# A change to a kernel

A Trainium2 kernel in raw Bass. Each change is traced through the code before it is run; then its result is given, and at the end why.

## The inputs

The reference program's inputs, by name, type and shape:

~~~text
L0_attn_x: float32 [2, 1024, 512]
L0_attn_Wq: float32 [512, 512]
L0_attn_bq: float32 [512]
L0_attn_Bq: float32 [16, 512]
L0_attn_Aq: float32 [512, 16]
L0_attn_Wk: float32 [512, 512]
L0_attn_bk: float32 [512]
L0_attn_Bk: float32 [16, 512]
L0_attn_Ak: float32 [512, 16]
L0_attn_Wv: float32 [512, 512]
L0_attn_bv: float32 [512]
L0_attn_Bv: float32 [16, 512]
L0_attn_Av: float32 [512, 16]
L0_attn_Wo: float32 [512, 512]
L0_attn_bo: float32 [512]
L0_attn_Bo: float32 [16, 512]
L0_attn_Ao: float32 [512, 16]
L0_ffn_Wg: float32 [512, 8]
L0_ffn_W1: float32 [8, 512, 704]
L0_ffn_W3: float32 [8, 512, 704]
L0_ffn_W2: float32 [8, 704, 512]
L0_ffn_sw1: float32 [512, 704]
L0_ffn_sw3: float32 [512, 704]
L0_ffn_sw2: float32 [704, 512]
~~~

## The kernel

This version passes the check below. Parts that the changes do not touch are left out, as marked.

~~~python
from contextlib import ExitStack
import concourse.bass as bass
from concourse import mybir
F32 = mybir.dt.float32
FR = mybir.dt.float32r
BF16 = mybir.dt.bfloat16
U32 = mybir.dt.uint32
ACT = mybir.ActivationFunctionType
ALU = mybir.AluOpType
AX = mybir.AxisListType
P = 128
B, L, D = 2, 1024, 512
T = B * L
NT = T // P
DC = D // P
HEADS = 16
HD = D // HEADS
HG = P // HD
NG = HEADS // HG
RANK = 16
LORA = 8.0 / RANK
SCALE = float(HD) ** -0.5
HALF = 512
KC = L // P
E = 8
CAP = T // E
F = 704
FC = 6
FTAIL = F - 5 * P
EPS = 1e-5
W_ORDER = (2, 0, 1, 3)
SPLIT = ((0, 0), (0, 1), (1, 0))
class Arena:
    def __init__(self, nc, start, end):
        self.nc, self.at, self.end = nc, start, end
    def __call__(self, name, shape, dt):
        size = mybir.dt.size(dt)
        for n in shape[1:]:
            size *= n
        t = self.nc.alloc_sbuf_tensor_at(name, shape, dt, offset=self.at)
        self.at += (size + 31) // 32 * 32
        assert self.at <= self.end, (name, self.at, self.end)
        return t
class Chain:
    def __init__(self, eng, sem, base=0):
        self.eng, self.sem, self.base, self.k = eng, sem, base, 0
    def __call__(self, ins):
        ins.then_inc(self.sem, 1)
        self.k += 1
        self.eng.wait_ge(self.sem, self.base + self.k)
SUMS_AT = 2
SUMS = 7
ADDS = 2 * (SUMS - 1)
RING = 4
WORK, SCORE = 3, 3
def proj_uses(m):
    return [("proj", m, hf) for hf in range(2)]
def smax_uses(ahead, start=0, stop=HG * HALF // P * 2):
    return [("smax", ahead, hh, qt, n) for hh in range(HG) for qt in range(HALF // P) for n in range(2)][start:stop]
EARLY = 17
LAST_SMAX = smax_uses(1)[-1]
PRO_USES = proj_uses(1) + proj_uses(0) + smax_uses(1) + [("mrow",)] + smax_uses(2, 0, EARLY) + proj_uses(1)
def half_uses(slot, last):
    odd = slot % 2
    plan = [[] for _ in range(KC)]
    if not (last and slot == 3):
        uses = smax_uses(1, EARLY)
        for kc, n in enumerate((3, 3, 3, 3, 3) if odd else (7, 7, 1)):
            plan[kc] += [uses.pop(0) for _ in range(n)]
        plan[5 if odd else 3].append(("mrow",))
    if not (last and slot >= 2):
        uses = smax_uses(2, 0, EARLY)
        for kc, n in zip(range(KC - 4, KC), (0, 3, 7, 7) if odd else (4, 4, 4, 5)):
            plan[kc] += [uses.pop(0) for _ in range(n)]
    if (odd and not last) or slot == 0 or (slot == 2 and not last):
        for kc, use in zip((6, 7) if odd else (0, 1), proj_uses(odd)):
            plan[kc].insert(HG, use)
    return plan
class Half:
    def __init__(self, g, h, last=False):
        self.g, self.h, self.slot, self.last = g, h, h % 4, last
        self.b, self.hf = self.slot // 2, h % 2
        self.first = isinstance(g, int) and g == 0 and h == 0
        self.plan = half_uses(self.slot, last)
        self.uses = [u for kc in self.plan for u in kc]
        self.start = len(PRO_USES) + sum(n_uses(i, last) for i in range(h))
        before = len(PRO_USES) if self.first else n_uses(h + 3, last and h > 0)
        self.before = before
    def halves(self, per, plus=0):
        return self.g * (4 * per) + (self.h * per + plus)
    def units(self, per, plus=0):
        return self.g * (2 * per) + (self.h // 2 * per + plus)
    def number(self, j):
        return self.g * GROUP_USES + (self.start + j)
    def bank_before(self, j):
        if j >= WORK:
            return j - WORK
        return max(k for k in range(self.before) if k % WORK == j) - self.before
    def after(self, kc, hh):
        return self.plan[kc][hh:] if hh == HG - 1 else self.plan[kc][hh:hh + 1]
    def find(self, use):
        return self.uses.index(use)
def n_uses(h, last):
    return sum(len(kc) for kc in half_uses(h % 4, last))
GROUP_USES = sum(n_uses(i, False) for i in range(4))
def all_halves(eng, half, end):
    half(Half(0, 0))
    with eng.Fori(0, NG - 1) as g:
        for h in range(1, 5):
            half(Half(g, h))
    for h in range(1, 4):
        half(Half(NG - 1, h, True))
    end(Half(NG - 1, 4, True))
CONV_BEFORE = {1: ((13, 0),), 2: ((13, 1), (2, 0)), 3: ((13, 2), (2, 1)), 4: ((13, 3), (2, 2)), 5: ((13, 4), (2, 3))}
CONV_OWN = {0: ((13, 5), (2, 4)), 1: ((2, 5),)}
def tail(c):
    return 0 if c < FC - 1 else P - FTAIL
def emit(nc, ctx, x, W, bias, bo, Bm, Am, Wg, W1, W3, W2, sw1, sw3, sw2, out):
    sems = {}
    def sem(name):
        if name not in sems:
            sems[name] = ctx.enter_context(nc.semaphore(name))
        return sems[name]
    bank = [ctx.enter_context(nc.psum_tensor(f"bank{i}", [P, 512], F32))[:] for i in range(8)]
    work, score_bank, ov, dn = bank[0:WORK], bank[WORK:WORK + SCORE], bank[6], bank[7]
    wt_d = nc.dram_tensor("wt_d", [4, 2, P, DC, D], F32).ap()
    v_d = nc.dram_tensor("v_d", [T, D], F32).ap()
    attn_d = nc.dram_tensor("attn_d", [D, T], F32).ap()
    xd_d = nc.dram_tensor("xd_d", [E * CAP, D], F32).ap()
    oe_d = nc.dram_tensor("oe_d", [E * CAP, D], F32).ap()
# ... lines 131 to 135 left out
    xT = [keep(f"xT{s}", [P, DC, T], FR) for s in ("hi", "lo")]
# ... lines 137 to 143 left out
    plane = [[att(f"plane_{m}{s}", [P, L], FR) for s in ("hi", "lo")] for m in "qk"]
    V = [att(f"V{i}", [P, KC, P], F32) for i in range(2)]
    Wsl = att("Wsl", [P, 2, 2, DC, P], FR)
    bcol = att("bcol", [P, 2], F32)
    mx = att("mx", [P, 16, 2], F32)
    nm = att("nm", [P, 16], F32)
    mrow = att("mrow", [16, P], FR)
# ... lines 151 to 204 left out
    def f32(ap):
        return ap.bitcast(F32)
    def cols(i, j):
        return bass.ds(i * 512 + j * P, P)
    def up_cols(wd, c):
        return wd.rearrange("(c p) h -> p c h", p=P)[:, :, c * P:min((c + 1) * P, F)]
    @block.sync
    def _(sp):
        def value(e):
            return e if isinstance(e, int) else sp.snap(e)
# ... lines 215 to 217 left out
        def load_w(n):
            if n >= 2:
                sp.wait_ge(sem("w_mm"), DC * (n - 1))
            sp.dma_start(w_raw[n % 2][:], W[W_ORDER[n]].rearrange("(c p) d -> p c d", p=P)).then_inc(sem(f"w_ld{n % 2}"), 16)
        def load_x(i):
            for j in range(4):
                if i:
                    sp.wait_ge(sem("x_t"), 4 * i + j - 3)
                sp.dma_start(xin[j][:], x_rows[(4 * i + j) * P:(4 * i + j + 1) * P, :]).then_inc(sem(f"x_ld{j}"), 16)
# ... lines 227 to 236 left out
        def load_slot(c):
            for m in range(2):
                for s in range(2):
                    sp.dma_start(f32(Wsl[:, m, s]), wt_d[m, s][:, :, bass.ds(c, P)]).then_inc(sem("slot_ld"), 16)
                sp.dma_start(bcol[:, m:m + 1],
                             bias[m][bass.ds(c, P)].rearrange("(p o) -> p o", o=1)).then_inc(sem("slot_ld"), 16)
        def load_v(b, c):
            sp.dma_start(V[b][:], v_rows[:, b * KC:(b + 1) * KC, bass.ds(c, P)]).then_inc(sem(f"v_ld{b}"), 16)
        def stack(b, m, need, ph=None):
            dst, parts, name = ((Qs[b], (0, 1, 0), f"q_stack{ph}"), (Ks[b], (0, 0, 1), "k_stack"))[m]
            part = slice(0, L) if m else slice(ph * HALF, (ph + 1) * HALF)
            sp.wait_ge(sem("wk_done"), need)
            for hh in range(HG):
                for r, s in enumerate(parts):
                    sp.dma_start(f32(dst[32 * r:32 * r + 32, hh, part]),
                                 f32(plane[m][s][32 * hh:32 * hh + 32, part])).then_inc(sem(name), 16)
        def put_mrow(b, hf, need):
            sp.wait_ge(sem("wk_done"), need)
            for hh in range(HG):
                sp.dma_start(f32(Qs[b][96:97, hh, hf * HALF:(hf + 1) * HALF]),
                             f32(mrow[4 * hh:4 * hh + 4, :])).then_inc(sem("mrow_ld"), 16)
        for i in range(2):
            for s in range(2):
                sp.wait_ge(sem(f"w_st{i}_{s}"), 16 * 4)
        load_slot(0)
        stack(0, 1, 2)
        for ph in range(2):
            stack(0, 0, 3 + ph, ph)
        for i in range(2):
            sp.wait_ge(sem(f"v_st{i}"), 16 * NT // 2)
        load_v(0, 0)
        put_mrow(0, 0, PRO_USES.index(("mrow",)) + 1)
        for i in range(2):
            for s in range(2):
                sp.wait_ge(sem(f"w_st{i}_{s}"), 16 * 6)
        def half(v):
            if ("proj", 0, 1) in v.uses:
                nb = 1 - v.b
                stack(nb, 1, value(v.number(v.find(("proj", 0, 0)) + 1)))
                for ph in range(2):
                    stack(nb, 0, value(v.number(v.find(("proj", 0, ph)) + 1)), ph)
                c, used = value(v.g * P + (v.h // 4 * P + v.b * P)), value(v.halves(KC))
                if not v.first:
                    sp.wait_ge(sem("pv_done"), used)
                load_v(nb, c)
            elif ("proj", 1, 0) in v.uses and v.slot == 1:
                c, need = value((v.g + 1) * P), value(v.number(0))
                sp.wait_ge(sem("wk_done"), need)
                load_slot(c)
            if ("mrow",) in v.uses:
                need = value(v.number(v.find(("mrow",)) + 1))
                put_mrow((v.slot + 1) % 4 // 2, 1 - v.hf, need)
            if not v.first:
                store(v)
        def store(v):
            b, hf = (v.slot + 3) % 4 // 2, 1 - v.hf
            r, need = value(v.g * P), value(v.halves(1, 1))
            sp.wait_ge(sem("at_done"), need)
            sp.dma_start(attn_d[bass.ds(r, P), b * L + hf * HALF:b * L + (hf + 1) * HALF],
                         attn_sb[hf][:]).then_inc(sem(f"at_st{hf}"), 16)
# ... lines 297 to 312 left out
        def load13(wa, wb, c):
            if c < FC - 1:
                da, db = raw13[c % 2][:, 0], raw13[c % 2][:, 1]
            else:
                da, db = raw13[c % 2][:, 0, :, 0:FTAIL], raw13[c % 2][:, 0, :, FTAIL:P]
            sp.dma_start(da, up_cols(wa, c)).then_inc(sem(f"raw13_ld{c % 2}"), 16)
            sp.dma_start(db, up_cols(wb, c)).then_inc(sem(f"raw13_ld{c % 2}"), 16)
        def load2(wc, c):
            sp.dma_start(raw2[c % 2][tail(c):P, :], wc[c * P:min((c + 1) * P, F), :]).then_inc(sem(f"raw2_ld{c % 2}"), 16)
        def load_set(wa, wb, wc, done, chunks):
            for kind, c in chunks:
                name = "conv13" if kind == 13 else "conv2"
                if not (isinstance(done, int) and done + c < 2):
                    need = value(done + (c - 1))
                    sp.wait_ge(sem(name), need)
                if kind == 13:
                    load13(wa, wb, c)
                else:
                    load2(wc, c)
# ... lines 332 to 358 left out
        def store_w(n):
            m = W_ORDER[n]
            for dc in range(DC):
                k = (n - 1) * DC + dc
                po.wait_ge(sem("w_lo"), k + DC + 1)
                for s in range(2):
                    po.dma_start(wt_d[m, s][:, dc, :], f32(w_stage[k % 2][s][:])).then_inc(sem(f"w_st{k % 2}_{s}"), 16)
        def store_v(i):
            for t in range(4 * i, 4 * i + 4):
                po.wait_ge(sem("v_done"), t + 1)
                po.dma_start(v_d[t * P:(t + 1) * P, :], v_sb[t % 2][:]).then_inc(sem(f"v_st{t % 2}"), 16)
# ... lines 370 to 382 left out
        def sums(v, first):
            if not first:
                po.wait_ge(sem("den_done"), v)
            for kc in range(1, SUMS):
                for p in range(2):
                    pr = slice(2 * p, 2 * p + 2)
                    po.wait_ge(sem("exp_done"), v * (HG * KC) + (HG * kc + 2 * p + 2))
                    if kc > 1:
                        po.wait_ge(sem("sum_done"), v * ADDS + (2 * (kc - 2) + p + 1))
                    po.tensor_tensor(psum[:, pr], (prob[0] if kc == 1 else psum)[:, pr], prob[kc % RING][:, pr],
                                     ALU.add).then_inc(sem("sum_done"), 1)
# ... lines 394 to 433 left out
    def _(pe):
        def split3(dst, lhs, rhs):
            for dc in range(DC):
                for k, (a, b) in enumerate(SPLIT):
                    mm = nc.tensor.matmul(dst, lhs(a, dc), rhs(b, dc), start=dc == 0 and k == 0,
                                          stop=dc == DC - 1 and k == 2)
            return mm
        def turn(dst, src):
            for c in range(DC):
                mm = nc.tensor.transpose(dst[:, c * P:(c + 1) * P], src[:, c * P:(c + 1) * P], ident[:])
            return mm
# ... lines 445 to 449 left out
        for n, m in enumerate(W_ORDER):
            for oc in range(DC):
                mm = nc.tensor.transpose(bank[n][0:RANK, oc * P:(oc + 1) * P], lora_a[:, m, oc, :], ident[:])
            mm.then_inc(sem("a_t"), 1)
        def weights(n):
            m = W_ORDER[n]
            pe.wait_ge(sem("a_ev"), n + 1)
            pe.wait_ge(sem(f"w_ld{n % 2}"), 16 * (n // 2 + 1))
            for dc in range(DC):
                k = n * DC + dc
                dst = bank[4 + k % 2]
                if k >= 2:
                    pe.wait_ge(sem("w_lo"), k - 1)
                nc.tensor.matmul(dst, lora_b[32 * m:32 * m + RANK, dc * P:(dc + 1) * P],
                                 lora_at[32 * m:32 * m + RANK, :], start=True, stop=False)
                for oc in range(DC):
                    mm = nc.tensor.matmul(dst[:, oc * P:(oc + 1) * P], w_raw[n % 2][:, oc, dc * P:(dc + 1) * P],
                                          ident[:], start=False, stop=oc == DC - 1)
                mm.then_inc(sem("w_mm"), 1)
        def turn_x(i):
            for j in range(4):
                pe.wait_ge(sem(f"x_ld{j}"), i * 16 + 16)
                if i:
                    pe.wait_ge(sem("x_lo"), i * 4 + (j - 3))
                turn(bank[j], xin[j]).then_inc(sem("x_t"), 1)
        def make_v(i):
            pe.wait_ge(sem("w_lo"), DC)
            for t in range(4 * i, 4 * i + 4):
                pe.wait_ge(sem("x_lo"), t + 1)
                if t >= 2:
                    pe.wait_ge(sem("v_done"), t - 1)
                split3(bank[6 + t % 2], lambda a, dc: xT[a][:, dc, t * P:(t + 1) * P],
                       lambda p, dc: wv[p][:, dc, :]).then_inc(sem("v_mm"), 1)
# ... lines 483 to 490 left out
        for i in (2, 3):
            turn_x(i)
            make_v(i)
        def use(j, kind, slot, need):
            dst = work[j % WORK]
            if kind[0] == "proj":
                _, m, ph = kind
                b = slot // 2 if m else 1 - slot // 2
                pe.wait_ge(sem("slot_ld"), need)
                c0 = b * L + ph * HALF
                mm = split3(dst, lambda a, dc: Wsl[:, m, a, dc, :], lambda p, dc: xT[p][:, dc, c0:c0 + HALF])
            elif kind[0] == "smax":
                _, ahead, hh, qt, part = kind
                b, hf = (slot + ahead) % 4 // 2, (slot + ahead) % 2
                q0 = hf * HALF + qt * P
                mm = nc.tensor.matmul(dst, Qs[b][0:96, hh, q0:q0 + P], Ks[b][0:96, hh, part * 512:part * 512 + 512],
                                      start=True, stop=True)
            else:
                pe.wait_ge(sem("nm_rdy"), need)
                mm = nc.tensor.transpose(dst[0:16, 0:P], nm[:], ident[:])
            mm.then_inc(sem("wk_full"), 1)
        pe.wait_ge(sem("x_lo"), NT)
        for n, kind in enumerate(PRO_USES):
            if kind == smax_uses(1)[0]:
                weights(3)
                for name in ("k_stack", "q_stack0", "q_stack1"):
                    pe.wait_ge(sem(name), 192)
            if n >= WORK:
                pe.wait_ge(sem("wk_done"), n - WORK + 1)
            use(n, kind, 0 if n < 2 else 3, {"proj": 96, "smax": 0, "mrow": 1}[kind[0]])
        pe.wait_ge(sem("ks_ones"), 2)
        pe.wait_ge(sem("w_lo"), 4 * DC)
        pe.wait_ge(sem("v_done"), NT)
        def score(v, i):
            kc, hh = i // HG, i % HG
            if i >= SCORE:
                pe.wait_ge(sem("exp_done"), v.halves(HG * KC, i - SCORE + 1))
            elif not v.first:
                held = max(k for k in range(HG * KC) if k % SCORE == i)
                pe.wait_ge(sem("exp_done"), v.halves(HG * KC, held + 1 - HG * KC))
            nc.tensor.matmul(score_bank[i % SCORE], Ks[v.b][0:97, hh, kc * P:(kc + 1) * P],
                             Qs[v.b][0:97, hh, v.hf * HALF:(v.hf + 1) * HALF], start=True,
                             stop=True).then_inc(sem("st_full"), 1)
        def values(v, kc):
            pe.wait_ge(sem("exp_done"), v.halves(HG * KC, HG * (kc + 1)))
            b = v.b if kc >= 0 else (v.slot + 3) % 4 // 2
            if kc == 0:
                pe.wait_ge(sem(f"v_ld{b}"), v.g * 16 + (v.h // 4 * 16 + 16))
                if not v.first:
                    pe.wait_ge(sem("ov_read"), v.halves(1))
            for hh in range(HG):
                mm = nc.tensor.matmul(ov[hh * HD:(hh + 1) * HD, :], V[b][:, kc % KC, hh * HD:(hh + 1) * HD],
                                      prob[kc % RING][:, hh, :], start=kc == 0, stop=kc == -1 or kc == KC - 1)
            mm.then_inc(sem("pv_done"), 1)
        def sums(v):
            pe.wait_ge(sem("sum_done"), v.halves(ADDS))
            pe.wait_ge(sem("at_done"), v.halves(1))
            parts = [prob[kc % RING] for kc in range(SUMS, KC)] + [psum]
            for k, part in enumerate(parts):
                for hh in range(HG):
                    mm = nc.tensor.matmul(dn[hh * HD:(hh + 1) * HD, :], ones32[:], part[:, hh, :],
                                          start=k == 0, stop=k == len(parts) - 1)
            mm.then_inc(sem("den_done"), 1)
        def half(v):
            needs = {"proj": v.g * 96 + (192 if v.h else 96), "smax": 0, "mrow": v.halves(1, 2)}
            pe.wait_ge(sem("mrow_ld"), v.halves(64, 64))
            j = 0
            for kc in range(KC):
                for i in range(HG):
                    score(v, HG * kc + i)
                    if i == 2 and (kc or not v.first):
                        values(v, kc - 1)
                    if i == 3 and kc == SUMS_AT and not v.first:
                        sums(v)
                    for kind in v.after(kc, i):
                        if kind == smax_uses(2)[0]:
                            pe.wait_ge(sem("k_stack"), v.units(192, 384))
                            pe.wait_ge(sem(f"q_stack{v.hf}"), v.units(192, 384))
                        pe.wait_ge(sem("wk_done"), v.number(v.bank_before(j) + 1))
                        use(j, kind, v.slot, needs[kind[0]])
                        j += 1
        def end(v):
            values(v, -1)
            sums(v)
        all_halves(pe, half, end)
        pe.wait_ge(sem("wk_done"), Half(NG - 1, 4, True).number(0))
        pe.wait_ge(sem("ov_read"), 4 * NG)
        pe.wait_ge(sem("at_done"), 4 * NG + 1)
        pe.wait_ge(sem("wo_ld"), 32)
        pe.wait_ge(sem("wgp_lo"), 1)
        def project(i):
            for j in range(4):
                pe.wait_ge(sem("at_lo"), i * 4 + (j + 3))
                if not isinstance(i, int):
                    pe.wait_ge(sem("y_done"), i * 4 + (j - 1))
                split3(bank[(0, 1, 4, 5)[j]], lambda a, dc: at[j % 2][a][:, dc, :],
                       lambda p, dc: wo[p][:, dc, :]).then_inc(sem("o_full"), 1)
        def turn_x1(i):
            for j in range(4):
                pe.wait_ge(sem("x1_rdy"), i * 4 + (j + 1))
                pe.wait_ge(sem("x1_lo"), i * 4 + (j + 3))
                turn(bank[2 + j % 2], x1b[j]).then_inc(sem("x1_t"), 1)
            pe.wait_ge(sem("x1_lo"), i * 4 + 8)
            pe.wait_ge(sem("lg_ev"), i + 1)
            split3(bank[6], lambda a, dc: wgp[a][:, dc, :],
                   lambda p, dc: xT[p][:, dc, bass.ds(i * 512, 512)]).then_inc(sem("lg_full"), 1)
# ... lines 597 to 611 left out
            def down(c):
                if c == 0:
                    pe.wait_ge(*banks_read)
                pe.wait_ge(sem("hid_lo"), q + (c + 3))
                pe.wait_ge(sem("conv2"), sets + (c + 1))
                p0 = tail(c)
                for i in range(width // P):
                    for k, (a, p) in enumerate(SPLIT):
                        mm = nc.tensor.matmul(bank[4 + i], hid[c % 2][a][p0:P, i * P:(i + 1) * P], w2[p][p0:P, c, :],
                                              start=c == 0 and k == 0, stop=c == FC - 1 and k == 2)
                mm.then_inc(sem("used2"), 1)
# ... lines 623 to 648 left out
    def _(ac):
        ACTV = nc.scalar.activation
        ac.sem_inc(sem("lg_ev"), 1)
        ac.sem_inc(sem("x1_put"), 4)
        ac.sem_inc(sem("oe_rdy"), 2)
        def turned(i, j, src, full, done):
            ac.wait_ge(sem(full[0]), i * 4 + (j + 1 + full[1]))
            ACTV(xT[0][:, :, cols(i, j)], src.rearrange("p (c n) -> p c n", c=DC), ACT.Identity).then_inc(sem(done), 1)
        for n, m in enumerate(W_ORDER):
            ac.wait_ge(sem("a_t"), n + 1)
            ACTV(lora_at[32 * m:32 * m + RANK, :], bank[n][0:RANK, :], ACT.Copy, scale=LORA).then_inc(sem("a_ev"), 1)
        def weights(n):
            for dc in range(DC):
                k = n * DC + dc
                ac.wait_ge(sem("w_mm"), k + 1)
                if k >= DC + 2:
                    ac.wait_ge(sem(f"w_st{k % 2}_0"), 16 * ((k - DC) // 2))
                ACTV(wv[0][:, dc, :] if n == 0 else w_stage[k % 2][0][:], bank[4 + k % 2],
                     ACT.Identity).then_inc(sem("w_hi"), 1)
        def turned_x(i):
            for j in range(4):
                turned(i, j, bank[j], ("x_t", 0), "x_hi")
# ... lines 671 to 674 left out
        weights(2)
        turned_x(2)
        turned_x(3)
        def plane_hi(kind, src, n, slot_need, stack_need):
            _, m, ph = kind
            ac.wait_ge(sem("wk_full"), n)
            ac.wait_ge(sem("slot_ld"), slot_need)
            if stack_need is not None:
                ac.wait_ge(sem("k_stack" if m else f"q_stack{ph}"), stack_need)
            ACTV(plane[m][0][:, ph * HALF:(ph + 1) * HALF], src, ACT.Identity,
                 bias=bcol[:, m:m + 1]).then_inc(sem("pl_hi"), 1)
        for n, kind in enumerate(proj_uses(1) + proj_uses(0)):
            plane_hi(kind, work[n % WORK], n + 1, 96, None)
        weights(3)
        for i in range(2):
            for s in range(2):
                ac.wait_ge(sem(f"w_st{i}_{s}"), 16 * 6)
            ac.wait_ge(sem(f"v_st{i}"), 16 * NT // 2)
        for n in range(len(PRO_USES) - 2, len(PRO_USES)):
            plane_hi(PRO_USES[n], work[n % WORK], n + 1, 96, 192)
        def half(v):
            for kc in range(KC):
                if kc >= RING or not v.first:
                    ac.wait_ge(sem("pv_done"), v.halves(KC, kc - RING + 1))
                if kc >= RING:
                    ac.wait_ge(sem("sum_done"), v.halves(ADDS, max(2, 2 * (kc - RING))))
                elif not v.first:
                    held = KC - RING + kc
                    if held < SUMS:
                        ac.wait_ge(sem("sum_done"), v.halves(ADDS, 2 * held - ADDS))
                    else:
                        ac.wait_ge(sem("den_done"), v.halves(1))
                for hh in range(HG):
                    i = HG * kc + hh
                    ac.wait_ge(sem("st_full"), v.halves(HG * KC, i + 1))
                    ACTV(prob[kc % RING][:, hh, :], score_bank[i % SCORE], ACT.Exp, scale=SCALE).then_inc(sem("exp_done"), 1)
                    if kc == 0 and hh == HG - 1 and not v.first:
                        take_ov(v)
                    for kind in v.after(kc, hh):
                        if kind[0] == "proj":
                            j = v.find(kind)
                            plane_hi(kind, work[j % WORK], v.number(j + 1), v.g * 96 + (192 if v.h else 96),
                                     v.units(192, 192 * (1 + v.slot % 2)))
        def take_ov(v):
            hf = 1 - v.hf
            ac.wait_ge(sem("pv_done"), v.halves(KC))
            ac.wait_ge(sem(f"at_st{hf}"), v.g * 32 + (16 * ((v.h - 1) // 2) + 16))
            ACTV(attn_sb[hf][:], ov, ACT.Copy).then_inc(sem("ov_read"), 1)
        all_halves(ac, half, take_ov)
        ac.wait_ge(sem("wgp_zero"), 2)
        ac.wait_ge(sem("wg_ld"), 16)
        ACTV(wgp[0][:, :, 0:E], wg_raw[:], ACT.Identity).then_inc(sem("wgp_hi"), 1)
        def at_hi(i):
            for j in range(4):
                ac.wait_ge(sem(f"at_ld{j % 2}"), i * 32 + 16 * (j // 2 + 1))
                ac.wait_ge(sem("o_full"), i * 4 + (j + 1))
                ACTV(at[j % 2][0][:], at_in[j % 2][:], ACT.Identity).then_inc(sem("at_hi"), 1)
        def x1_hi(i):
            for j in range(4):
                turned(i, j, bank[2 + j % 2], ("x1_t", 0), "x1_hi")
                ACTV(rows[:, bass.ds(i * 4 + j, 1), :].rearrange("p o d -> p (o d)"), x1b[j][:],
                     ACT.Copy).then_inc(sem("x1_put"), 1)
            ac.wait_ge(sem("lg_full"), i + 1)
            ACTV(lgT[:, bass.ds(i * 512, 512)], bank[6][0:E, :], ACT.Copy).then_inc(sem("lg_ev"), 1)
        def root(k, name):
            ac.wait_ge(sem(name + "_var"), k)
            ACTV(ln_s[:], ln_v[:], ACT.Sqrt).then_inc(sem(name + "_root"), 1)
# ... lines 742 to 790 left out
        def expert(e, first=False, last=False):
            steps(e * FC + 4 * FC, CAP, (e + 1, e * FC + 3 * FC), None if last else (e + 2, e * FC + 4 * FC))
            ac.wait_ge(sem("used2"), e * FC + (5 * FC + 2))
            for i in range(2):
                if not first:
                    ac.wait_ge(sem(f"oe_st{i}"), e * 16)
                ACTV(oe_sb[i][:], bank[4 + i], ACT.Copy).then_inc(sem("oe_rdy"), 1)
        expert(0, first=True)
# ... lines 799 to 804 left out
    def _(ve):
        TT, TS, RED = nc.vector.tensor_tensor, nc.vector.tensor_scalar, nc.vector.tensor_reduce
        ve.sem_inc(sem("at_done"), 1)
# ... lines 808 to 814 left out
        for i in range(2):
            ve.sem_inc(sem(f"at_st{i}"), 16)
        def turned(i, j, src, hi, lo):
            ve.wait_ge(sem(hi), i * 4 + (j + 1))
            TT(xT[1][:, :, cols(i, j)], src.rearrange("p (c n) -> p c n", c=DC), f32(xT[0][:, :, cols(i, j)]),
               ALU.subtract).then_inc(sem(lo), 1)
        def weights(n):
            for dc in range(DC):
                k = n * DC + dc
                hi, lo = (wv[s][:, dc, :] if n == 0 else w_stage[k % 2][s][:] for s in range(2))
                ve.wait_ge(sem("w_hi"), k + 1)
                if k >= DC + 2:
                    ve.wait_ge(sem(f"w_st{k % 2}_1"), 16 * ((k - DC) // 2))
                TT(lo, bank[4 + k % 2], f32(hi), ALU.subtract).then_inc(sem("w_lo"), 1)
        def turned_x(i):
            for j in range(4):
                turned(i, j, bank[j], "x_hi", "x_lo")
        def make_v(i):
            for t in range(4 * i, 4 * i + 4):
                ve.wait_ge(sem("v_mm"), t + 1)
                if t >= 2:
                    ve.wait_ge(sem(f"v_st{t % 2}"), 16 * (t // 2))
                TT(v_sb[t % 2][:], bank[6 + t % 2], bv_bc[:], ALU.add).then_inc(sem("v_done"), 1)
# ... lines 838 to 845 left out
        for i in (2, 3):
            turned_x(i)
            make_v(i)
        def use(kind, j, n, hi_need, stack_need):
            src = work[j % WORK]
            ve.wait_ge(sem("wk_full"), n)
            if kind[0] == "proj":
                _, m, ph = kind
                part = slice(ph * HALF, (ph + 1) * HALF)
                ve.wait_ge(sem("pl_hi"), hi_need)
                ins = nc.vector.scalar_tensor_tensor(out=plane[m][1][:, part], in0=src, scalar=bcol[:, m:m + 1],
                                                     in1=f32(plane[m][0][:, part]), op0=ALU.add, op1=ALU.subtract)
            elif kind[0] == "smax":
                _, _, hh, qt, part = kind
                ins = RED(mx[:, 4 * hh + qt, part:part + 1], src, AX.X, ALU.max)
            else:
                if stack_need is not None:
                    ve.wait_ge(sem("mrow_ld"), stack_need)
                ins = nc.vector.tensor_copy(mrow[:], src[0:16, 0:P])
            ins.then_inc(sem("wk_done"), 1)
            if kind == LAST_SMAX:
                ve.wait_ge(sem("wk_done"), n)
                RED(nm[:], mx[:], AX.X, ALU.max, negate=True).then_inc(sem("nm_rdy"), 1)
        for n, kind in enumerate(PRO_USES):
            use(kind, n, n + 1, n + 1 if n < 4 else n + 7 - len(PRO_USES), None)
            if n == 3:
                weights(3)
        def half(v):
            j = 0
            for kc, uses in enumerate(v.plan):
                for kind in uses:
                    use(kind, j, v.number(j + 1), v.halves(2, 7 + (kind[2] if kind[0] == "proj" else 0)), v.halves(64, 64))
                    j += 1
                if kc >= SUMS_AT and not v.first:
                    before, quarters = (0, 0, 0, 0, 1, 2, 3, 4)[kc - 1:kc + 1] if v.hf else (0, 0, 0, 0, 3, 4, 4, 4)[kc - 1:kc + 1]
                    invert(v, before, quarters)
                    if quarters == 4 > before:
                        norm_out(v)
        def invert(v, start, stop):
            if start == 0:
                ve.wait_ge(sem("den_done"), v.halves(1))
            for q in range(start, stop):
                nc.vector.reciprocal(rden[:, q * P:(q + 1) * P], dn[:, q * P:(q + 1) * P]).then_inc(sem("rden"), 1)
        def norm_out(v):
            hf = 1 - v.hf
            ve.wait_ge(sem("rden"), v.halves(4))
            ve.wait_ge(sem("ov_read"), v.halves(1))
            TT(attn_sb[hf][:], attn_sb[hf][:], rden[:], ALU.mult).then_inc(sem("at_done"), 1)
        def end(v):
            invert(v, 0, 4)
            norm_out(v)
# ... lines 897 to 899 left out
        def row(t):
            return rows[:, bass.ds(t, 1), :].rearrange("p o d -> p (o d)")
        def at_rest(i, j):
            ve.wait_ge(sem("at_hi"), i * 4 + (j + 1))
            TT(at[j % 2][1][:], at_in[j % 2][:], f32(at[j % 2][0][:]), ALU.subtract).then_inc(sem("at_lo"), 1)
        def scale_of(link, k, name):
            for j in range(4):
                ins = nc.vector.bn_aggr(mv[:, j], st6[:, j])
            link(ins)
            TS(ln_v[:], mv[:, :, 1], EPS, None, ALU.add).then_inc(sem(name + "_var"), 1)
            ve.wait_ge(sem(name + "_root"), k)
            link(nc.vector.reciprocal(ln_r[:], ln_s[:]))
            link(TT(ln_t[:], ln_r[:], ln_r[:], ALU.mult))
            link(TT(ln_t[:], ln_t[:], ln_v[:], ALU.mult))
            link(TS(ln_t[:], ln_t[:], -0.5, 1.5, ALU.mult, ALU.add))
            link(TT(ln_r[:], ln_r[:], ln_t[:], ALU.mult))
        def tiles(i, link):
            at_rest(i, 0)
            at_rest(i, 1)
            for j in range(4):
                ve.wait_ge(sem("o_full"), i * 4 + (j + 3))
                ve.wait_ge(sem("xb_rdy"), i * 4 + (j + 1))
                TT(yb[j][:], bank[(0, 1, 4, 5)[j]], xr[j % 2][:], ALU.add).then_inc(sem("y_done"), 1)
                if j < 2:
                    at_rest(i, j + 2)
                ve.wait_ge(sem("y_done"), i * 4 + (j + 3))
                link(nc.vector.bn_stats(st6[:, j], yb[j][:]))
        def norm(i, link):
            scale_of(link, i + 1, "ln1")
            for j in range(4):
                ve.wait_ge(sem("x1_put"), i * 4 + (j + 1))
                TS(x1b[j][:], yb[j][:], mv[:, j, 0:1], ln_r[:, j:j + 1], ALU.subtract, ALU.mult).then_inc(sem("x1_rdy"), 1)
        def x1_rest(i):
            for j in range(4):
                turned(i, j, bank[2 + j % 2], "x1_hi", "x1_lo")
# ... lines 935 to 945 left out
        def over_e(t):
            return t[:].unsqueeze(2).to_broadcast([P, NT, E])
        def by_t(b):
            return b[:, 0:P].rearrange("p (t e) -> p t e", e=E)
# ... lines 950 to 986 left out
        def conv(kind, c, sets):
            if kind == 13:
                ve.wait_ge(sem("conv13_hi"), sets * FC + (c + 1))
                s0, s1 = 2 * c, min(2 * c + 2, 2 * FC - 1)
                TT(w13[1][:, s0:s1], raw13[c % 2][:, 0:s1 - s0], f32(w13[0][:, s0:s1]), ALU.subtract).then_inc(sem("conv13"), 1)
            else:
                ve.wait_ge(sem("conv2_hi"), sets * FC + (c + 1))
                p0 = tail(c)
                TT(w2[1][p0:P, c], raw2[c % 2][p0:P, :], f32(w2[0][p0:P, c]), ALU.subtract).then_inc(sem("conv2"), 1)
# ... lines 996 to 1008 left out
        def add_shared(i):
            ve.wait_ge(sem("used2"), i * FC + (FC + 2))
            for j in range(4):
                TT(row(i * 4 + j), bank[4 + j], row(i * 4 + j), ALU.add).then_inc(sem("acc_done"), 1)
# ... lines 1013 to 1045 left out
_INS = ["L0_attn_x"] + [f"L0_attn_{k}{m}" for m in "qkvo" for k in "WbBA"] + [
    "L0_ffn_Wg", "L0_ffn_W1", "L0_ffn_W3", "L0_ffn_W2", "L0_ffn_sw1", "L0_ffn_sw3", "L0_ffn_sw2"]
_OUTS = [((B, L, D), "float32")]
def build(nc, args):
    by_name = dict(zip(_INS + ["out"], args))
    per = {k: [by_name[f"L0_attn_{k}{m}"] for m in "qkvo"] for k in "WbBA"}
    ff = [by_name[f"L0_ffn_{n}"] for n in ("Wg", "W1", "W3", "W2", "sw1", "sw3", "sw2")]
    with ExitStack() as ctx:
        emit(nc, ctx, by_name["L0_attn_x"], per["W"], per["b"][:3], per["b"][3], per["B"], per["A"], *ff, by_name["out"])
def kernel(**inputs):
# ... lines 1056 to 1061 left out
    for name in _INS:
        a = _np.ascontiguousarray(inputs[name])
        arrays[f"in_{name}_dram"] = a
        args.append(nc.dram_tensor(f"in_{name}_dram", a.shape, _mybir.dt.from_np(a.dtype), kind="ExternalInput").ap())
    for i, (shape, dtype) in enumerate(_OUTS):
        dt = _mybir.dt.from_np(_np.dtype(dtype))
        args.append(nc.dram_tensor(f"out_{i}_dram", shape, dt, kind="ExternalOutput").ap())
# ... lines 1069 to 1072 left out
~~~

## The check

Each version is built for the chip and then run in the instruction-level simulator with its race detector on. The run must end, and the outputs must be finite and agree with the reference within bounds. A version can fail by a data race, a semaphore race, a deadlock, NaN or inf, wrong values, a read of memory that it has not written, or a refusal by the build. The simulator fills memory that was never written with NaN and refuses most reads of bytes that still belong to an earlier tile. The race detector takes semaphore waits and drains, with what follows from them, as order. Queue order serves between TensorE's matmuls and transposes, except in the row-tile case below; on another engine it does not order a compute instruction's write after an earlier compute instruction's read, whatever the distance. It also counts as data races, when nothing orders them, two engines on one PSUM bank and 32-partition quadrant, reads included; two matmuls from different row tiles of one tiling mode into one bank and quadrant; and two Pool instructions in which different Q7 cores both read or both write the same 16 partitions, the cores being counted from each operand's start partition. A wait on an engine's compute instruction covers its earlier compute instructions. Most reads of SBUF or PSUM bytes last written under another tensor's name are refused, padding included.

## Change 1, to the kernel above

~~~diff
--- before.py
+++ after.py
@@ -48,18 +48,18 @@
         ins.then_inc(self.sem, 1)
         self.k += 1
         self.eng.wait_ge(self.sem, self.base + self.k)
+INVERTED = ((0, 0, 3, 4, 4, 4, 4, 4), (0, 0, 0, 1, 3, 4, 4, 4))
 SUMS_AT = 2
 SUMS = 7
 ADDS = 2 * (SUMS - 1)
 RING = 4
 WORK, SCORE = 3, 3
-def proj_uses(m):
-    return [("proj", m, hf) for hf in range(2)]
 def smax_uses(ahead, start=0, stop=HG * HALF // P * 2):
     return [("smax", ahead, hh, qt, n) for hh in range(HG) for qt in range(HALF // P) for n in range(2)][start:stop]
 EARLY = 17
 LAST_SMAX = smax_uses(1)[-1]
-PRO_USES = proj_uses(1) + proj_uses(0) + smax_uses(1) + [("mrow",)] + smax_uses(2, 0, EARLY) + proj_uses(1)
+PRO_USES = smax_uses(1) + [("mrow",)] + smax_uses(2, 0, EARLY)
+PRO_PROJ = [(1, 0), (1, 1), (0, 0), (0, 1), (1, 0), (1, 1)]
 def half_uses(slot, last):
     odd = slot % 2
     plan = [[] for _ in range(KC)]
@@ -72,16 +72,17 @@
         uses = smax_uses(2, 0, EARLY)
         for kc, n in zip(range(KC - 4, KC), (0, 3, 7, 7) if odd else (4, 4, 4, 5)):
             plan[kc] += [uses.pop(0) for _ in range(n)]
-    if (odd and not last) or slot == 0 or (slot == 2 and not last):
-        for kc, use in zip((6, 7) if odd else (0, 1), proj_uses(odd)):
-            plan[kc].insert(HG, use)
     return plan
+def half_proj(slot, last):
+    if last and slot:
+        return {}
+    return {6: (1, 0), 7: (1, 1)} if slot % 2 else {0: (0, 0), 1: (0, 1)}
 class Half:
     def __init__(self, g, h, last=False):
         self.g, self.h, self.slot, self.last = g, h, h % 4, last
         self.b, self.hf = self.slot // 2, h % 2
         self.first = isinstance(g, int) and g == 0 and h == 0
-        self.plan = half_uses(self.slot, last)
+        self.plan, self.proj = half_uses(self.slot, last), half_proj(self.slot, last)
         self.uses = [u for kc in self.plan for u in kc]
         self.start = len(PRO_USES) + sum(n_uses(i, last) for i in range(h))
         before = len(PRO_USES) if self.first else n_uses(h + 3, last and h > 0)
@@ -96,6 +97,8 @@
         if j >= WORK:
             return j - WORK
         return max(k for k in range(self.before) if k % WORK == j) - self.before
+    def projected(self, plus=0):
+        return self.halves(2, len(PRO_PROJ) + plus)
     def after(self, kc, hh):
         return self.plan[kc][hh:] if hh == HG - 1 else self.plan[kc][hh:hh + 1]
     def find(self, use):
@@ -242,14 +245,21 @@
                              bias[m][bass.ds(c, P)].rearrange("(p o) -> p o", o=1)).then_inc(sem("slot_ld"), 16)
         def load_v(b, c):
             sp.dma_start(V[b][:], v_rows[:, b * KC:(b + 1) * KC, bass.ds(c, P)]).then_inc(sem(f"v_ld{b}"), 16)
-        def stack(b, m, need, ph=None):
+        def stack(b, m, pairs=range(HG // 2), ph=None):
             dst, parts, name = ((Qs[b], (0, 1, 0), f"q_stack{ph}"), (Ks[b], (0, 0, 1), "k_stack"))[m]
             part = slice(0, L) if m else slice(ph * HALF, (ph + 1) * HALF)
-            sp.wait_ge(sem("wk_done"), need)
-            for hh in range(HG):
-                for r, s in enumerate(parts):
-                    sp.dma_start(f32(dst[32 * r:32 * r + 32, hh, part]),
-                                 f32(plane[m][s][32 * hh:32 * hh + 32, part])).then_inc(sem(name), 16)
+            for pair in pairs:
+                for hh in (2 * pair, 2 * pair + 1):
+                    for r, s in enumerate(parts):
+                        sp.dma_start(f32(dst[32 * r:32 * r + 32, hh, part]),
+                                     f32(plane[m][s][32 * hh:32 * hh + 32, part])).then_inc(sem(f"{name}_{pair}"), 16)
+        def stack_unit(b, need, need_last):
+            sp.wait_ge(sem("pj_done"), need)
+            for pair in range(HG // 2):
+                stack(b, 1, (pair,))
+                stack(b, 0, (pair,), 0)
+            sp.wait_ge(sem("pj_done"), need_last)
+            stack(b, 0, ph=1)
         def put_mrow(b, hf, need):
             sp.wait_ge(sem("wk_done"), need)
             for hh in range(HG):
@@ -259,9 +269,7 @@
             for s in range(2):
                 sp.wait_ge(sem(f"w_st{i}_{s}"), 16 * 4)
         load_slot(0)
-        stack(0, 1, 2)
-        for ph in range(2):
-            stack(0, 0, 3 + ph, ph)
+        stack_unit(0, 3, 4)
         for i in range(2):
             sp.wait_ge(sem(f"v_st{i}"), 16 * NT // 2)
         load_v(0, 0)
@@ -270,18 +278,15 @@
             for s in range(2):
                 sp.wait_ge(sem(f"w_st{i}_{s}"), 16 * 6)
         def half(v):
-            if ("proj", 0, 1) in v.uses:
-                nb = 1 - v.b
-                stack(nb, 1, value(v.number(v.find(("proj", 0, 0)) + 1)))
-                for ph in range(2):
-                    stack(nb, 0, value(v.number(v.find(("proj", 0, ph)) + 1)), ph)
+            if v.proj and v.slot % 2 == 0:
+                stack_unit(1 - v.b, value(v.projected(1)), value(v.projected(2)))
                 c, used = value(v.g * P + (v.h // 4 * P + v.b * P)), value(v.halves(KC))
                 if not v.first:
                     sp.wait_ge(sem("pv_done"), used)
-                load_v(nb, c)
-            elif ("proj", 1, 0) in v.uses and v.slot == 1:
-                c, need = value((v.g + 1) * P), value(v.number(0))
-                sp.wait_ge(sem("wk_done"), need)
+                load_v(1 - v.b, c)
+            elif v.proj and v.slot == 1:
+                c, need = value((v.g + 1) * P), value(v.projected())
+                sp.wait_ge(sem("pj_done"), need)
                 load_slot(c)
             if ("mrow",) in v.uses:
                 need = value(v.number(v.find(("mrow",)) + 1))
@@ -451,11 +456,11 @@
             for oc in range(DC):
                 mm = nc.tensor.transpose(bank[n][0:RANK, oc * P:(oc + 1) * P], lora_a[:, m, oc, :], ident[:])
             mm.then_inc(sem("a_t"), 1)
-        def weights(n):
+        def weights(n, start=0, stop=DC):
             m = W_ORDER[n]
             pe.wait_ge(sem("a_ev"), n + 1)
             pe.wait_ge(sem(f"w_ld{n % 2}"), 16 * (n // 2 + 1))
-            for dc in range(DC):
+            for dc in range(start, stop):
                 k = n * DC + dc
                 dst = bank[4 + k % 2]
                 if k >= 2:
@@ -491,36 +496,44 @@
         for i in (2, 3):
             turn_x(i)
             make_v(i)
-        def use(j, kind, slot, need):
+        def project_unit(m, ph, slot, slot_need):
+            pe.wait_ge(sem("slot_ld"), slot_need)
+            c0 = (slot // 2 if m else 1 - slot // 2) * L + ph * HALF
+            split3(dn, lambda a, dc: Wsl[:, m, a, dc, :], lambda p, dc: xT[p][:, dc, c0:c0 + HALF]).then_inc(sem("pj_full"), 1)
+        def use(j, kind, slot, nm_need):
             dst = work[j % WORK]
-            if kind[0] == "proj":
-                _, m, ph = kind
-                b = slot // 2 if m else 1 - slot // 2
-                pe.wait_ge(sem("slot_ld"), need)
-                c0 = b * L + ph * HALF
-                mm = split3(dst, lambda a, dc: Wsl[:, m, a, dc, :], lambda p, dc: xT[p][:, dc, c0:c0 + HALF])
-            elif kind[0] == "smax":
+            if kind[0] == "smax":
                 _, ahead, hh, qt, part = kind
                 b, hf = (slot + ahead) % 4 // 2, (slot + ahead) % 2
                 q0 = hf * HALF + qt * P
                 mm = nc.tensor.matmul(dst, Qs[b][0:96, hh, q0:q0 + P], Ks[b][0:96, hh, part * 512:part * 512 + 512],
                                       start=True, stop=True)
             else:
-                pe.wait_ge(sem("nm_rdy"), need)
+                pe.wait_ge(sem("nm_rdy"), nm_need)
                 mm = nc.tensor.transpose(dst[0:16, 0:P], nm[:], ident[:])
             mm.then_inc(sem("wk_full"), 1)
         pe.wait_ge(sem("x_lo"), NT)
+        pe.wait_ge(sem("v_done"), NT)
+        for n, (m, ph) in enumerate(PRO_PROJ[:4]):
+            if n:
+                pe.wait_ge(sem("pj_done"), n)
+            project_unit(m, ph, 0 if m else 3, 96)
+            weights(3, n, n + 1)
         for n, kind in enumerate(PRO_USES):
-            if kind == smax_uses(1)[0]:
-                weights(3)
-                for name in ("k_stack", "q_stack0", "q_stack1"):
-                    pe.wait_ge(sem(name), 192)
+            if kind[0] == "smax" and kind[1] == 1 and kind[2] in (0, 2) and kind[3:] == (0, 0):
+                pe.wait_ge(sem(f"k_stack_{kind[2] // 2}"), 96)
+                pe.wait_ge(sem(f"q_stack0_{kind[2] // 2}"), 96)
+            if kind == smax_uses(2)[0]:
+                for pair in range(HG // 2):
+                    pe.wait_ge(sem(f"q_stack1_{pair}"), 96)
+                for i, (m, ph) in enumerate(PRO_PROJ[4:]):
+                    pe.wait_ge(sem("pj_done"), 4 + i)
+                    project_unit(m, ph, 1, 96)
             if n >= WORK:
                 pe.wait_ge(sem("wk_done"), n - WORK + 1)
-            use(n, kind, 0 if n < 2 else 3, {"proj": 96, "smax": 0, "mrow": 1}[kind[0]])
+            use(n, kind, 3, 1)
         pe.wait_ge(sem("ks_ones"), 2)
         pe.wait_ge(sem("w_lo"), 4 * DC)
-        pe.wait_ge(sem("v_done"), NT)
         def score(v, i):
             kc, hh = i // HG, i % HG
             if i >= SCORE:
@@ -545,6 +558,8 @@
         def sums(v):
             pe.wait_ge(sem("sum_done"), v.halves(ADDS))
             pe.wait_ge(sem("at_done"), v.halves(1))
+            if v.proj and v.slot % 2 == 0:
+                pe.wait_ge(sem("pj_done"), v.projected(2))
             parts = [prob[kc % RING] for kc in range(SUMS, KC)] + [psum]
             for k, part in enumerate(parts):
                 for hh in range(HG):
@@ -552,7 +567,6 @@
                                           start=k == 0, stop=k == len(parts) - 1)
             mm.then_inc(sem("den_done"), 1)
         def half(v):
-            needs = {"proj": v.g * 96 + (192 if v.h else 96), "smax": 0, "mrow": v.halves(1, 2)}
             pe.wait_ge(sem("mrow_ld"), v.halves(64, 64))
             j = 0
             for kc in range(KC):
@@ -562,13 +576,21 @@
                         values(v, kc - 1)
                     if i == 3 and kc == SUMS_AT and not v.first:
                         sums(v)
-                    for kind in v.after(kc, i):
-                        if kind == smax_uses(2)[0]:
-                            pe.wait_ge(sem("k_stack"), v.units(192, 384))
-                            pe.wait_ge(sem(f"q_stack{v.hf}"), v.units(192, 384))
+                    for n, kind in enumerate(v.after(kc, i)):
+                        if kc in v.proj and i == HG - 1 and n == 1:
+                            project_next(v, kc)
+                        if kind[0] == "smax" and kind[1] == 2 and kind[2] in (0, 2) and kind[3:] == (0, 0):
+                            pe.wait_ge(sem(f"k_stack_{kind[2] // 2}"), v.units(96, 192))
+                            pe.wait_ge(sem(f"q_stack{v.hf}_{kind[2] // 2}"), v.units(96, 192))
                         pe.wait_ge(sem("wk_done"), v.number(v.bank_before(j) + 1))
-                        use(j, kind, v.slot, needs[kind[0]])
+                        use(j, kind, v.slot, v.halves(1, 2))
                         j += 1
+        def project_next(v, kc):
+            m, ph = v.proj[kc]
+            pe.wait_ge(sem("pj_done"), v.projected(ph))
+            if m == 1 and not v.first:
+                pe.wait_ge(sem("at_done"), v.halves(1, 1))
+            project_unit(m, ph, v.slot, v.g * 96 + (192 if v.h else 96))
         def end(v):
             values(v, -1)
             sums(v)
@@ -657,8 +679,8 @@
         for n, m in enumerate(W_ORDER):
             ac.wait_ge(sem("a_t"), n + 1)
             ACTV(lora_at[32 * m:32 * m + RANK, :], bank[n][0:RANK, :], ACT.Copy, scale=LORA).then_inc(sem("a_ev"), 1)
-        def weights(n):
-            for dc in range(DC):
+        def weights(n, start=0, stop=DC):
+            for dc in range(start, stop):
                 k = n * DC + dc
                 ac.wait_ge(sem("w_mm"), k + 1)
                 if k >= DC + 2:
@@ -675,23 +697,23 @@
         weights(2)
         turned_x(2)
         turned_x(3)
-        def plane_hi(kind, src, n, slot_need, stack_need):
-            _, m, ph = kind
-            ac.wait_ge(sem("wk_full"), n)
+        def plane_hi(m, ph, n, slot_need, stack_need):
+            ac.wait_ge(sem("pj_full"), n)
             ac.wait_ge(sem("slot_ld"), slot_need)
             if stack_need is not None:
-                ac.wait_ge(sem("k_stack" if m else f"q_stack{ph}"), stack_need)
-            ACTV(plane[m][0][:, ph * HALF:(ph + 1) * HALF], src, ACT.Identity,
+                for pair in range(HG // 2):
+                    ac.wait_ge(sem(f"k_stack_{pair}" if m else f"q_stack{ph}_{pair}"), stack_need)
+            ACTV(plane[m][0][:, ph * HALF:(ph + 1) * HALF], dn, ACT.Identity,
                  bias=bcol[:, m:m + 1]).then_inc(sem("pl_hi"), 1)
-        for n, kind in enumerate(proj_uses(1) + proj_uses(0)):
-            plane_hi(kind, work[n % WORK], n + 1, 96, None)
-        weights(3)
+        for n, (m, ph) in enumerate(PRO_PROJ[:4]):
+            plane_hi(m, ph, n + 1, 96, None)
+            weights(3, n, n + 1)
         for i in range(2):
             for s in range(2):
                 ac.wait_ge(sem(f"w_st{i}_{s}"), 16 * 6)
             ac.wait_ge(sem(f"v_st{i}"), 16 * NT // 2)
-        for n in range(len(PRO_USES) - 2, len(PRO_USES)):
-            plane_hi(PRO_USES[n], work[n % WORK], n + 1, 96, 192)
+        for n, (m, ph) in enumerate(PRO_PROJ[4:]):
+            plane_hi(m, ph, n + 5, 96, 96)
         def half(v):
             for kc in range(KC):
                 if kc >= RING or not v.first:
@@ -710,11 +732,10 @@
                     ACTV(prob[kc % RING][:, hh, :], score_bank[i % SCORE], ACT.Exp, scale=SCALE).then_inc(sem("exp_done"), 1)
                     if kc == 0 and hh == HG - 1 and not v.first:
                         take_ov(v)
-                    for kind in v.after(kc, hh):
-                        if kind[0] == "proj":
-                            j = v.find(kind)
-                            plane_hi(kind, work[j % WORK], v.number(j + 1), v.g * 96 + (192 if v.h else 96),
-                                     v.units(192, 192 * (1 + v.slot % 2)))
+                if kc in v.proj:
+                    m, ph = v.proj[kc]
+                    plane_hi(m, ph, v.projected(ph + 1), v.g * 96 + (192 if v.h else 96),
+                             v.units(96, 96 * (1 + v.slot % 2)))
         def take_ov(v):
             hf = 1 - v.hf
             ac.wait_ge(sem("pv_done"), v.halves(KC))
@@ -818,8 +839,8 @@
             ve.wait_ge(sem(hi), i * 4 + (j + 1))
             TT(xT[1][:, :, cols(i, j)], src.rearrange("p (c n) -> p c n", c=DC), f32(xT[0][:, :, cols(i, j)]),
                ALU.subtract).then_inc(sem(lo), 1)
-        def weights(n):
-            for dc in range(DC):
+        def weights(n, start=0, stop=DC):
+            for dc in range(start, stop):
                 k = n * DC + dc
                 hi, lo = (wv[s][:, dc, :] if n == 0 else w_stage[k % 2][s][:] for s in range(2))
                 ve.wait_ge(sem("w_hi"), k + 1)
@@ -846,16 +867,16 @@
         for i in (2, 3):
             turned_x(i)
             make_v(i)
-        def use(kind, j, n, hi_need, stack_need):
+        def plane_lo(m, ph, n):
+            part = slice(ph * HALF, (ph + 1) * HALF)
+            ve.wait_ge(sem("pl_hi"), n)
+            nc.vector.scalar_tensor_tensor(out=plane[m][1][:, part], in0=dn, scalar=bcol[:, m:m + 1],
+                                           in1=f32(plane[m][0][:, part]), op0=ALU.add,
+                                           op1=ALU.subtract).then_inc(sem("pj_done"), 1)
+        def use(kind, j, n, stack_need):
             src = work[j % WORK]
             ve.wait_ge(sem("wk_full"), n)
-            if kind[0] == "proj":
-                _, m, ph = kind
-                part = slice(ph * HALF, (ph + 1) * HALF)
-                ve.wait_ge(sem("pl_hi"), hi_need)
-                ins = nc.vector.scalar_tensor_tensor(out=plane[m][1][:, part], in0=src, scalar=bcol[:, m:m + 1],
-                                                     in1=f32(plane[m][0][:, part]), op0=ALU.add, op1=ALU.subtract)
-            elif kind[0] == "smax":
+            if kind[0] == "smax":
                 _, _, hh, qt, part = kind
                 ins = RED(mx[:, 4 * hh + qt, part:part + 1], src, AX.X, ALU.max)
             else:
@@ -866,21 +887,33 @@
             if kind == LAST_SMAX:
                 ve.wait_ge(sem("wk_done"), n)
                 RED(nm[:], mx[:], AX.X, ALU.max, negate=True).then_inc(sem("nm_rdy"), 1)
+        for n, (m, ph) in enumerate(PRO_PROJ[:4]):
+            plane_lo(m, ph, n + 1)
+            weights(3, n, n + 1)
         for n, kind in enumerate(PRO_USES):
-            use(kind, n, n + 1, n + 1 if n < 4 else n + 7 - len(PRO_USES), None)
-            if n == 3:
-                weights(3)
+            use(kind, n, n + 1, None)
+            if kind == ("mrow",):
+                for i, (m, ph) in enumerate(PRO_PROJ[4:]):
+                    plane_lo(m, ph, i + 5)
         def half(v):
-            j = 0
+            j, late = 0, None
             for kc, uses in enumerate(v.plan):
-                for kind in uses:
-                    use(kind, j, v.number(j + 1), v.halves(2, 7 + (kind[2] if kind[0] == "proj" else 0)), v.halves(64, 64))
+                for i, kind in enumerate(uses):
+                    if late and i == 3:
+                        plane_lo(*late, v.projected(late[1] + 1))
+                        late = None
+                    use(kind, j, v.number(j + 1), v.halves(64, 64))
                     j += 1
-                if kc >= SUMS_AT and not v.first:
-                    before, quarters = (0, 0, 0, 0, 1, 2, 3, 4)[kc - 1:kc + 1] if v.hf else (0, 0, 0, 0, 3, 4, 4, 4)[kc - 1:kc + 1]
+                if late:
+                    plane_lo(*late, v.projected(late[1] + 1))
+                late = v.proj.get(kc)
+                before, quarters = ((0,) + INVERTED[v.hf])[kc:kc + 2]
+                if quarters > before and not v.first:
                     invert(v, before, quarters)
-                    if quarters == 4 > before:
+                    if quarters == 4:
                         norm_out(v)
+            if late:
+                plane_lo(*late, v.projected(late[1] + 1))
         def invert(v, start, stop):
             if start == 0:
                 ve.wait_ge(sem("den_done"), v.halves(1))
~~~

### Trace

1. Hunks in order.
- `INVERTED` table added. `proj_uses` removed. `PRO_USES` is now 32 smax + mrow + 17 smax = 50 uses. `PRO_PROJ` has six units.
- `half_uses` loses projections; `half_proj`, `Half.proj` and `projected` are added.
- sp: `stack` by pair on `k_stack_{pair}` and `q_stack{ph}_{pair}`; `stack_unit` waits `pj_done`; `load_slot` waits `pj_done`.
- pe: `weights` by range; projections go to `dn` (bank 7), incrementing `pj_full`; new waits in `sums`; `project_next` runs at `n == 1`.
- ac: `plane_hi` reads `dn`. ve: `plane_lo` reads `dn` and increments `pj_done`; inversion follows `INVERTED`.

2. Counts. HG=4, HALF//P=4, so smax is 32. Each pair stack posts 2 heads × 3 parts × 16 = 96 per unit, k and each q alike. The waits of 96 at first and `v.units(96, 192)` later match. Projected units per half are 2: h=0 does q (indices 6, 7), h=1 does k (8, 9), and so on. `halves(2, 6)` gives done-before counts of 6 at h=0 and 8 at h=1. Order in the prologue: k0, k1, q0, q1, then k0, k1 of the next unit.

3. Do all halves project until the last group? Non-last: every slot projects. Last: h=1..3 give {}, h=4 is `end` only. Half(g,4) has slot 0 with last False, so it projects q. Half(NG-1,1,True): slot 1, {}. The old code had slot 1 last: no projection. Slot 2 last: none. But `("proj",0,1)` for slot 0 includes b1 of the last group. Consistent.

4. Plane reuse in the prologue. Next k `plane_hi` waits k_stack pairs at 96: the first k stack has been read. `plane_lo` follows through `pl_hi`. In `stack_unit(0, 3, 4)` need 3 covers k0, k1, q0. sp issues k pair 0, q0 pair 0, pair 1, then on 4 q1. Can PE's wait for `q_stack1` before the second k projections deadlock? It needs only pj_done 4. No.

5. Prologue dn and bank 7. `make_v` uses banks 6 and 7; `v_done >= NT` now precedes the projections, closing bank 7. `weights(3, n, n+1)` uses banks 4 and 5 with k=12+n, waiting `w_lo >= k-1`. PE order: wait pj_done n (if n > 0), project n, weights 3/n. ac: plane_hi n (wait pj_full n+1), weights(3,n). ve: plane_lo, weights. No cycle. Pool `store_w(3)` waits w_lo 13+; w_st waits: k=12,13 need `16*((k-4)//2)`=64, stored from k 4..11, 4 per parity: 64. k=14 needs 80, the store of k=12, whose pool wait is w_lo 13. sp waits w_st of 64 before `load_slot(0)`: satisfied by n=1,2. But with weights(3) interleaved, w_st may already pass 64 while sp waits. Is that a semaphore race? The slot wait closes it: PE project 0 waits slot_ld 96, which follows sp's w_st wait; weights(3,0) is after it on PE. So store k=12 follows the sp wait. Good. Old code had the same two-stage structure.

6. v_st waits: sp `v_st >= 16*8` is the final value. Fine. w_st 96: final value for parity with 2 from n=3. Fine. The ac wait on 96 sits before plane_hi of unit 4. Pool order after store_w(3) is left out in part (order of store_v and store_w). If pool does store_w(2), store_v(2,3), then store_w(3), v_done is already complete. Fine.

7. Does w_raw load for n=3 go to w_raw[1] with no new order? `load_w(3)` waits w_mm 8. Unchanged.

8. smax prologue. `work` is banks 0-2, last used by turn_x(3), whose readers finished with `x_lo >= NT`. n ≥ 3 waits wk_done n-2. Score banks are 3, 4, 5: weights(3) is covered by `w_lo >= 16` before the halves; bank 3 by x_lo. The prologue smax has hh 0,1 with pair 0 and hf: slot 3, ahead 1 gives slot 4%4=0, b=0, hf=0: q_stack0. Waits at hh 0 and 2. The smax(2) uses: slot 5%4=1, hf=1: q_stack1, waited. k_stack pairs waited earlier.

9. mx hazard: `RED(nm)` after LAST_SMAX, then EARLY smax write mx. On ve, the write to mx after the nm read. Before, the same sequence had mrow between: use mrow waits `wk_full`, whose PE transpose waits nm_rdy. That closes it. Here mrow is index 32, still after the smax uses. In halves likewise.

10. Prologue ve order: after mrow, plane_lo for 5 and 6, then EARLY uses. PE order: smax, mrow, q_stack1, project (pj_done 4), project (pj_done 5), then smax(2). ac: plane_hi 5 and 6 need k_stack 96. PE's project of unit 5 waits pj_done 5, from ve's plane_lo. ve: mrow done, then plane_lo. Besides the stack waits, the PE smax work waits wk_done only. No cycle.

11. Wait: `mrow_ld` and sp order. sp: stack_unit, v_st wait, load_v, put_mrow(0,0,33), w_st 96. v_st final is reached independently. put_mrow writes Qs[0] row 96, disjoint from 0:96.

12. First half. Plan for slot 0: kc0 7, kc1 7, kc2 1, mrow at 3, kc4 to 7 get 4,4,4,5. kc0 has 7 uses: `after(kc,3)` is plan[3:], n=1 is use 4. So `project_next` runs. kc1: the same. Odd slots: kc 6 has 7 (two lists: kc 0..4 get 3 each, mrow at 5, kc 4..7 get 0,3,7,7). kc5: mrow + 3 = 4. kc6 and kc7: 7 each, giving n=1. But is the odd slot's projection reached for slot 3 not last? Yes.

13. Does the early/late total match? EARLY 17: even 4+4+4+5=17; odd 0+3+7+7=17. The rest 15: 3×5, 7+7+1. Good.

14. PE waits in the half: project q0 waits pj_done `projected(0)`: at first 6. Next `sums` for slot even waits `projected(2)`, so dn is free of q1's readers before the sums at kc 2. For odd slots sums at kc=2 writes dn after the previous half's last dn readers: q1's plane_lo in the even half and, except at h=0, that half's reciprocals, covered by the `at_done` wait at `v.halves(1)` in `sums`. The even half had sums waiting projected(2), except the first (h=0), where no sums runs. ve reads of q1's `plane_lo` follow `use` of kc 2, before the mrow use of kc 3, and PE waits those `wk_done` counts later in h=0. A wait on an engine's compute instruction covers its earlier compute instructions, so h=1 is closed too.

15. Odd halves: k0 overwrites the sums in `dn`. `pe.wait_ge(sem("at_done"), v.halves(1, 1))` at h=1 is 2: the initial 1 plus `norm_out` of that half, issued after all four reciprocals. `INVERTED[1]` reaches 4 at kc 5, `INVERTED[0]` at kc 3. The pairs (before, quarters) are (0,1), (1,3), (3,4) and (0,3), (3,4), so each quarter is inverted once. `rden` is rewritten only after `den_done`, whose sums waited for the prior `at_done`.

16. Can PE and ve block each other? Even half:
- PE issues kc 1 uses 0 to 3, then waits for q0's `pj_done`; ve runs `plane_lo` q0 before kc 1 use 3. ac's `plane_hi` q0 comes after the kc 0 exps and needs nothing later.
- At kc 2, the single use is issued after score i=0. ve then runs q1's `plane_lo`, then waits `den_done`. PE reaches `sums` at i=3 with `projected(2)` coming.
- ac at kc 3 waits `den_done`; `plane_hi` q1 already ran after kc 1.

Odd half: k0 at kc 6, `norm_out` is at kc 5. k1 at kc 7 waits for k0's `plane_lo`, before ve's use 3. k1's `plane_lo` ends the half, and the next q0 waits for it with `projected(0)`. No cycle.

17. Are plane overwrites ordered after the stacks? ac at h=0 waits q at 96; h=1 waits k at 192 (prologue and h=0 stacks); h=2 q 192; h=3 k 288; h=4 q 288. Each equals the stacks issued so far, and both pairs are waited. ve's low plane follows through `pl_hi`. The next increments follow `pj_done` of a unit behind these waits, so no count is met by another unit's DMA.

18. Are the Ks/Qs overwrites safe? At h=2 sp waits `projected(1)` = 11, so the q0 projection finished. On PE it follows every h=1 score and every smax on Qs[0], Ks[0]. The Trainium skill states that matmuls complete in program order. Closed.

19. Reads of new stacks: smax(2) at h=0 waits 192 on pair 0; index 16 is (hh 2, 0, 0), the 17th, and waits on pair 1. The remaining smax(1) and scores come later on PE. At Half(3,1,True): 3·192+192=768; stacks are 2+2·3=8, times 96 = 768. Closed.

20. Slots: `load_slot` at h=1 waits `projected()` = 8, so q1 has read Wsl and `bcol`. k at h=1 waits 192. The g=1, h=1 wait is 288. Closed.

21. Numbering: each full half has 15+1+17 = 33 uses, `GROUP_USES` 132, `PRO_USES` 50. `bank_before(0..2)` in h=0 gives -2, -1, -3, the uses 48, 49, 47 on banks 0, 1, 2. Later halves give -3, -2, -1. The last h=2 has 16, h=3 none.

22. Bank 7 sharing: ac and ve read `dn` in turn through `pl_hi`; invert waits `den_done`. `split3` starts with `start` over all quadrants, and `sums` starts each column tile afresh, so written bits are reset. `scalar_tensor_tensor` has one PSUM tensor input; legal.

23. Weighing. No fault found. The riskiest new access is a projection or sum overwriting `dn` while another engine still reads it; the `pj_done` and `at_done` waits in `sums` and ahead of the projections, with step 14's `wk_done` waits for the first half, close it. Left-out Pool order matters little, since every wait involved was already final or chained. The forecast is that the version passes.

Verdict before the run: it passes the check (chance of passing: 88 in 100).

### Result

The version deadlocked.

~~~text
DeadlockException: Deadlock detected!
simulate(): machine quiescent with 48 timeline(s) still parked — deadlock:
  core 0 I-1043: parked on SemWait { wait: SyncWait { sync_type: semaphore, id: 132, ant_name: Some("at_st1"), wait_mode: sem_ge_imm, wait_value: Some(144), wait_reg: None }, receive_overhead_ns: 35 }
  core 0 I-3985: parked on SemWait { wait: SyncWait { sync_type: semaphore, id: 116, ant_name: Some("pj_done"), wait_mode: sem_ge_imm, wait_value: Some(40), wait_reg: None }, receive_overhead_ns: 29 }
[cut]
~~~

## Trying a fix

The message, cut after two waits, parks one engine on `pj_done` at 40. `pj_done` gets 6 prologue increments plus 2 from each of 13 halves, 32 in all; halves 1 to 3 of the last group project nothing. PE's `end` calls `sums` with `Half(NG - 1, 4, True)`: `projected(2)` is 24 + 8 + 6 + 2 = 40. The new `if last and slot:` lets slot 0 through, so `v.proj` is filled for a half that never runs. `at_st1` at 144 is likely the final store's wait, starved by the missing sums. `half_proj` must be empty for every last half; mending it there also serves every reader of `v.proj`. A second slot slip: `project_unit(m, ph, 1, 96)` takes batch 0, where the old code passed slot 3, batch 1, which `stack_unit` stacks in half 0.

~~~diff
--- before.py
+++ after.py
@@ -75,5 +75,5 @@
     return plan
 def half_proj(slot, last):
-    if last and slot:
+    if last:
         return {}
     return {6: (1, 0), 7: (1, 1)} if slot % 2 else {0: (0, 0), 1: (0, 1)}
@@ -529,5 +529,5 @@
                 for i, (m, ph) in enumerate(PRO_PROJ[4:]):
                     pe.wait_ge(sem("pj_done"), 4 + i)
-                    project_unit(m, ph, 1, 96)
+                    project_unit(m, ph, 3, 96)
             if n >= WORK:
                 pe.wait_ge(sem("wk_done"), n - WORK + 1)
~~~

With an empty `proj`, the final `sums` waits only for `sum_done` and `at_done`. The loop's fourth half keeps `last` False, so its q projection stays. Its dn readers are already covered by that half's own `sums` wait. Slot 3 gives the prologue's second K unit batch 1, already complete in `xT`, and changes no count. The remaining risk is a race or wrong value that the deadlock hid; recounting the stack and bank waits shows none. Chance of passing: 88 in 100.

The patched version passed the check.

The run confirms that with both hunks the check ends and the outputs agree; the patched version was not run on a chip. The patch cures the fault and gives up no overlap or part of the change: it removes a wait that nothing could satisfy. The failing run showed only the deadlock. The slot 3 hunk rests on the code, since no run tested either hunk alone. The link from `at_st1` to the final store is a guess at left-out lines, marked likely.

## Why change 1 failed

A wait above the total of all increments is never met; the rule follows from the code's own counts. A chip would hang too, since the Trainium skill's page on debugging hangs lists unsatisfiable semaphore waits as a cause.

Before the change, `half_uses` also listed projections for the last slot 0, but harmlessly. `end` issued none of them, and `sums` had no wait on projections, because they used the `work` banks and not `dn`. Moving them to `dn` called for a wait in `sums`, and that wait looks at `v.proj`.

The second fault is one of values: a K projection has to read the batch whose `Ks` its planes are stacked into. The removed call kept this with `0 if n < 2 else 3`.

The trace in hindsight. Step 3 stopped too early at "Last: h=1..3 give {}, h=4 is `end` only." That sentence is true as it stands, but the step did not evaluate `last and slot` at slot 0, nor ask whether `end` reads `proj`. Step 14 then took the `projected(2)` wait in `sums` as safe without the call from `end`, and step 16 searched for cycles only inside ordinary halves.

Step 10 went through the last two prologue projections for order only and never worked out the batch that their slot selects. Both got `c0` = 0 and 512, so step 2's "then k0, k1 of the next unit" was false as well. The patched version has neither fault. Step 23's "No fault found" was false twice.

To carry over. When a wait's target comes from a per-half helper, evaluate helper and target for the object passed to the closing `end` call and compare with the total of increments. When a projection call is moved, recompute its slot-derived column offset against the removed call's.
